# A change to a kernel

A Trainium2 kernel in raw Bass. Each change is traced through the code before it is run; then its result is given, and at the end why.

## The inputs

From the reference program:

~~~python
kernel_name = 'mk_xattn_ffn_d2_seqx_r8_412e62'
~~~

The reference program's inputs, by name, type and shape:

~~~text
x: float32 [8, 128, 256]
ctx_2048: float32 [8, 128, 256]
L0_xattn_encoding: float32 [2, 1, 1, 256, 8]
L0_xattn_Wq: float32 [128, 128]
L0_xattn_bq: float32 [128]
L0_xattn_Wk: float32 [128, 128]
L0_xattn_bk: float32 [128]
L0_xattn_Wv: float32 [128, 128]
L0_xattn_bv: float32 [128]
L0_xattn_Wm: float32 [128, 128]
L0_xattn_bm: float32 [128]
L0_ffn_router_weight: float32 [16, 256]
L0_ffn_e_bias: float32 [16]
L0_ffn_w_up: float32 [16, 256, 128]
L0_ffn_w_down: float32 [16, 128, 256]
L0_ffn_shared_up: float32 [256, 512]
L0_ffn_shared_down: float32 [512, 256]
L1_xattn_Wq: float32 [256, 256]
L1_xattn_Wk: float32 [256, 256]
L1_xattn_Wv: float32 [256, 256]
L1_ffn_W: float32 [256, 256]
L1_ffn_bias: float32 [256]
L1_ffn_rw1: float32 [64, 256]
L1_ffn_rb1: float32 [64]
L1_ffn_rw2: float32 [32, 64]
L1_ffn_rb2: float32 [32]
L1_ffn_A: float32 [16, 16, 256]
L1_ffn_B: float32 [16, 256, 16]
L1_ffn_gates: float32 [16]
~~~

## The kernel

This version passes the check below. Parts that the changes do not touch are left out, as marked.

~~~python
import itertools
import math
from contextlib import ExitStack
import numpy as np
import concourse.bass as bass
from concourse import mybir
F32 = mybir.dt.float32
BF16 = mybir.dt.bfloat16
I32 = mybir.dt.int32
ALU = mybir.AluOpType
ACT = mybir.ActivationFunctionType
AX_X = mybir.AxisListType.X
P = 128
NB = 8
D = 256
HD = 8
LN_EPS = 1e-5
RMS_EPS = 1e-6
SCALE = HD ** -0.5
TERMS = 6
ROWS = 64
MAX_ROW = 46
VROW = 40
QUADS = 4
SETS = 3
PAIRS = 8
NE = 16
INTER = 128
SHARED = 512
NCH = NE + SHARED // INTER
TOK = NB * P
HALF = TOK // 2
RH = 64
# ... lines 34 to 56 left out
def build(nc, t, out):
    with ExitStack() as ctx:
        def sb(name, shape, dt=F32):
            return ctx.enter_context(nc.sbuf_tensor(name, shape, dt))
        def sem(name):
            return ctx.enter_context(nc.semaphore(name))
        psum = ctx.enter_context(nc.psum_tensor("psum", [P, 8, 512], F32))
# ... lines 64 to 70 left out
        xn = [sb(f"xn{i}", [P, D]) for i in range(2)]
# ... lines 72 to 90 left out
        vt = [sb(f"vt{i}", [P, 2, 16, VROW]) for i in range(2)]
# ... lines 92 to 102 left out
        xnT = low_flat[:, 0:2 * TOK].rearrange("p (f n) -> p f n", f=2)
# ... lines 104 to 111 left out
        before = sb("before", [P, P], BF16)
# ... lines 113 to 115 left out
        earlier = sb("earlier", [P, 4, 4])
# ... lines 117 to 137 left out
        xT1 = sb("xT1", [P, 2, P])
        sq = sb("sq", [P, 2 * D])
# ... lines 140 to 152 left out
        nrb1 = sb("nrb1", [2 * RH, 2])
        eh = sb("eh", [2 * RH, HALF // 2])
        zh = sb("zh", [2 * RH, HALF // 2])
# ... lines 156 to 168 left out
        misc_full = sem("misc_full")
        misc_free = sem("misc_free")
        st_full = sem("st_full")
        exp_done = sem("exp_done")
        pv_done = sem("pv_done")
# ... lines 174 to 207 left out
        eh_done = sem("eh_done")
        wide_done = sem("wide_done")
# ... lines 210 to 213 left out
        x_copied = sem("x_copied")
# ... lines 215 to 245 left out
        stacked_v = sem("stacked_v")
# ... lines 247 to 262 left out
        def misc(u):
            return psum[:, 4 + (u % 3 if u < A_END else u % 2), :]
# ... lines 265 to 281 left out
        def tile_w(n, t_):
            at = 2 * (n % 2) + t_
# ... lines 284 to 293 left out
        def gather_buf(b, k):
            at = (2 * b + k) * D + (2 * b + k >= NB) * (NCH - NE) * INTER
# ... lines 296 to 331 left out
        for use_ in PROLOGUE:
            PRO_AT[use_] = N_PRO
            N_PRO += banks_of(use_)
        A_AT, A_END = {}, N_PRO
        for b_ in range(NB):
# ... lines 337 to 340 left out
        def first_use(start, uses, steps, flags, b):
            if isinstance(b, int):
                return start + sum(count(uses, steps, flags, x) for x in range(b))
            per = count(uses, steps, flags, 1)
            return start + count(uses, steps, flags, 0) - per + per * b
        CHUNK = NCH // 4
        FFN_IN = 16 * (2 * 4 + 2)
        B_EARLY = 6
# ... lines 349 to 358 stand in the diff
            return B_END + C_PRO.index((kind, b)) + 1
# ... lines 360 to 408 stand in the diff
            return ((0, 1, 2, 3), (4, 5), (6, 7))[n]
        def dh_cols(n):
            return (slice(0, 2 * P), slice(0, P), slice(P, 2 * P))[n]
        def xt_bank(b):
            return psum[:, 4 + b % 2, :]
        wm_bank, lg_bank, rank_bank = psum[:, 6, 0:D], psum[:, 7, 0:NB * NE], psum[:, 6, 0:P + NE]
# ... lines 415 to 433 left out
        def take_third(eng, par, tens=slice(0, 2)):
# ... lines 435 to 588 left out
        def _(pe):
# ... lines 590 to 676 left out
            def a_use(use, bank, u):
                kind, b = use[0:2]
                late = any(u == A_AT["v+wm", x] + 3 for x in range(NB - 1))
# ... lines 680 to 700 left out
            for b in range(NB):
                for spot in range(2 * PAIRS):
                    step = spot // 2
# ... lines 704 to 715 left out
            def transposes(blocks, bank):
                for n, blk in enumerate(blocks):
                    last = nc.tensor.transpose(bank[:, n * P:(n + 1) * P], blk, eye[:])
                last.then_inc(misc_full, 1)
# ... lines 720 to 815 left out
            for n in range(2 * N_SHARED):
# ... lines 817 to 819 left out
                if n in (3, 4):
# ... lines 821 to 827 stand in the diff
            def d_use(kind, n, bank):
                if kind == "dxT":
                    pe.wait_ge(xn_ready, 3 * NB + n + 1)
                    transposes([d_xn(n)[:, f * P:(f + 1) * P] for f in range(2)], bank)
# ... lines 832 to 838 stand in the diff
                            last = nc.tensor.matmul(bank[RH * (i % 2):RH * (i % 2) + RH, at:at + P], w1[:, f, :],
                                                    xnT[:, f, b * P:(b + 1) * P], start=(f == 0), stop=(f == 1))
                    last.then_inc(misc_full, 1)
                else:
                    pe.wait_ge(silu_done, 1 + 2 * n)
                    for j in range(4):
# ... lines 845 to 864 stand in the diff
                elif kind == "qT":
                    transposes([qkn[:, 0, f * P:(f + 1) * P] for f in range(2)], bank)
                elif kind == "v":
# ... lines 868 to 870 left out
                    last.then_inc(misc_full, 1)
# ... lines 872 to 874 left out
            def scores_c(b, k):
                par = b % SETS
                pe.wait_ge(exp_done, NB * PAIRS + b * C_STEPS + k)
                if k == 0:
                    for half in range(2):
                        pe.wait_ge(keys_c[par][half], 16 * (b // SETS + 1))
                        if b:
# ... lines 882 to 889 stand in the diff
                            at, rows = 2 * pp + ch, slice(ROWS * s, ROWS * s + ROWS)
                            last = nc.tensor.matmul(exp_buf(k)[:, s, at * P:(at + 1) * P],
# ... lines 892 to 895 left out
            def pv_c(b, par, k):
                pe.wait_ge(exp_done, NB * PAIRS + b * C_STEPS + k + 2)
                if k % 2 == 0:
                    pe.wait_ge(pv_free, NB + 2 * b + k // 2 + 1)
                v = vt[par][:].rearrange("m a h r -> m (a h) r")
                for pp in range(2):
                    for j in range(4):
                        h = 4 * pp + j
                        at = 4 * (j % 2) + 2 * pp + j // 2
                        g = 2 * (k % 2) + pp
                        last = nc.tensor.matmul(pv_bank(k // 2)[32 * j:32 * j + 32, g * P:(g + 1) * P],
                                                v[:, 8 * k + h, 8:40], prob[k % 2][:, at * P:(at + 1) * P],
                                                start=True, stop=True)
                last.then_inc(pv_done, 1)
# ... lines 910 to 959 left out
            def place_queries(part, made):
                pe.wait_ge(made, NB + 1)
                for g, kp in itertools.product(range(4), range(2)):
                    rows = slice(32 * g, 32 * g + 32)
                    last = nc.tensor.matmul(psum[:, 4 + g, kp * D:(kp + 1) * D],
                                            place[rows, part, 16 * kp:16 * kp + 16, :].rearrange("c l t -> c (l t)"),
                                            parts[0][rows, 0, part, :], start=(part == 0 and kp == 0), stop=(part == 2),
                                            skip_group_check=True)
# ... lines 968 to 974 stand in the diff
            pe.wait_ge(relu_done, 3 * N_SHARED)
            pro_use("xT", 1)
            pro_use("q", 1)
            pe.wait_ge(misc_free, pro_gone("q", 0))
            pe.wait_ge(y_out, TILE_PAIRS)
            pro_use("qT", 0)
# ... lines 981 to 983 left out
            place_queries(1, mid_done)
# ... lines 985 to 1031 stand in the diff
                if b >= 2:
                    pe.wait_ge(wt_done, b - 1)
                    pe.wait_ge(result, min(b - 1, N_RAW))
                pe.wait_ge(wxa_done, b + 1)
                for f in range(2):
                    last = nc.tensor.transpose(psum[:, 6 + b % 2, f * P:(f + 1) * P], wxa[b % 4][:, f * P:(f + 1) * P],
                                               eye[:])
                last.then_inc(wt_full, 1)
            def delta(b):
                pe.wait_ge(wt_done, b + 1)
                for f in range(2):
# ... lines 1043 to 1071 stand in the diff
                    flip_wxa(b + 1)
                delta(b)
        @block.scalar
        def _(act):
            def exps(b, k):
                act.wait_ge(st_full, b * PAIRS + k + 1)
                nc.scalar.activation(prob[(b * PAIRS + k) % 3][:], exp_buf(k).rearrange("p a n -> p (a n)"), ACT.Exp,
                                     scale=SCALE).then_inc(exp_done, 1)
            def first_parts(b):
# ... lines 1081 to 1083 left out
                nc.scalar.copy(parts[b % 2][:, :, 0, :], qk[:]).then_inc(hi_done, 1)
            def second_parts(b):
                act.wait_ge(rest_done, b + 1)
                nc.scalar.copy(parts[b % 2][:, :, 1, :], qk_rest[:]).then_inc(mid_done, 1)
            def take_values(b):
                u = A_AT["v+wm", b - 1]
                act.wait_ge(misc_full, u + 1)
                if b >= 2:
                    act.wait_ge(pv_done, QUADS * (b - 1))
# ... lines 1093 to 1126 left out
            def activate(c, g):
# ... lines 1128 to 1130 left out
                nc.scalar.activation(rel[n % 2][:, 0:width], psum[:, n % 2, 0:width], ACT.Relu).then_inc(relu_done, 1)
# ... lines 1132 to 1141 left out
            def square_keys(p):
                act.wait_ge(k_full, p + 1)
                nc.scalar.activation(k_squares(p), psum[:, p, :], ACT.Square).then_inc(k_squared, 1)
                nc.scalar.copy(k_flat(p), psum[:, p, :]).then_inc(k_raw, 1)
# ... lines 1146 to 1151 left out
            def keys_mid(p):
                act.wait_ge(k_rest, p + 1)
                nc.scalar.copy(k_parts(p)[:, :, 1, :], qk_rest[:]).then_inc(k_mid, 1)
# ... lines 1155 to 1174 left out
            for n in range(TILE_PAIRS):
                if n + 1 < TILE_PAIRS:
                    take_weights(n + 1)
                wide = len(tiles_of(n)) * P
                act.wait_ge(u_full, n + 1)
                nc.scalar.activation(rel[n % 2][:, 0:wide], psum[:, n % 2, 0:wide], ACT.Relu).then_inc(r_done, 1)
                act.wait_ge(r_done, n + 1)
                nc.scalar.activation(act2[n % 2][:, 0:wide], rel[n % 2][:, 0:wide], ACT.Square).then_inc(s_done, 1)
# ... lines 1183 to 1191 left out
            def squares(b, full, bank):
                act.wait_ge(misc_full, full)
                nc.scalar.activation(sq[:, 0:D], bank[:, 0:D], ACT.Square).then_inc(sq_done, 1)
            def guess_roots(b):
                act.wait_ge(ss_ready, b + 1)
                nc.scalar.activation(log_s[:], ss[b % 2][:], ACT.Ln, bias=eps_v[:, b:b + 1], scale=1.0
                                     ).then_inc(log_done, 1)
                act.wait_ge(log_done, 2 * b + 1)
                nc.scalar.activation(guess[b % 2][:, 0, :], log_s[:], ACT.Exp, bias=lead[:], scale=-0.5
                                     ).then_inc(log_done, 1)
                act.wait_ge(log_done, 2 * b + 2)
                nc.scalar.activation(guess[b % 2][:, 1, :], guess[b % 2][:, 0, :], ACT.Square).then_inc(guessed, 1)
            def first_parts_c(full, bank, par, gone):
                act.wait_ge(misc_full, full)
                if gone == 0:
                    act.wait_ge(placed, 4)
                elif gone is not None:
                    act.wait_ge(parts_c[par], gone * 48)
                nc.scalar.copy(parts[par][:, 0, 0, :], bank[:, 0:D]).then_inc(hi_done, 1)
# ... lines 1211 to 1216 stand in the diff
                               ).then_inc(stacked_a, 1)
            def pro_split(b):
                act.wait_ge(parts_out[b], parts_count(NB - 2 + b))
                first_parts_c(pro_full("qT", b), pro_bank("qT", b), b, None)
                second_parts_c(pro_gone("qT", b), b)
            squares(0, pro_full("q", 0), pro_bank("q", 0))
            guess_roots(0)
            squares(1, pro_full("q", 1), pro_bank("q", 1))
            pro_split(0)
            guess_roots(1)
# ... lines 1227 to 1248 stand in the diff
                nc.scalar.activation(ln_log[:, blocks], ln_v[:, blocks], ACT.Ln).then_inc(ln_step, 1)
                act.wait_ge(ln_step, 3 * j + 1)
                nc.scalar.activation(ln_g[:, 0, blocks], ln_log[:, blocks], ACT.Exp, bias=lead[:], scale=-0.5
                                     ).then_inc(ln_step, 1)
                act.wait_ge(ln_step, 3 * j + 2)
                nc.scalar.activation(ln_g[:, 1, blocks], ln_g[:, 0, blocks], ACT.Square).then_inc(ln_step, 1)
# ... lines 1255 to 1309 stand in the diff
            take_wxa(1)
            gap_exp(1)
# ... lines 1312 to 1314 left out
        def _(pool):
            steps = Steps(pool, pool_step)
            def rotate(ready):
                pool.wait_ge(misc_free, ready)
# ... lines 1319 to 1325 left out
            def negate(ready, half):
                pool.wait_ge(misc_free, ready)
# ... lines 1328 to 1335 left out
            nc.gpsimd.memset(vt[1][:], 0.0).then_inc(init, 1)
# ... lines 1337 to 1366 left out
            for b in range(NB):
# ... lines 1368 to 1371 left out
                if b + 3 < NB:
                    rotate(A_AT["k", b + 3] + 1)
                    rest(b + 3, (b + 3) % 2)
                    if b + 4 < NB:
                        pool.wait_ge(misc_free, PRO_AT["q", 2] + 1 if b == 0 else A_AT["q", b + 2] + 1)
# ... lines 1377 to 1426 left out
            for b in range(NB):
                pool.wait_ge(xn_ready, 3 * NB + b + 1)
# ... lines 1429 to 1435 stand in the diff
        def _(dve):
            steps = Steps(dve, dve_step)
            def rsqrt(o, var, scale, eps, n, work=None):
                v, a = work or (rs_v[:, 0:n], rs_a[:, 0:n])
                steps.then(nc.vector.tensor_scalar(v, var, scale * ROOT_GAIN ** 2,
# ... lines 1441 to 1474 left out
            def factors(ten, bank):
# ... lines 1476 to 1479 left out
                last.then_inc(misc_free, 1)
# ... lines 1481 to 1483 left out
            def row_max(pair, s, bank):
                half, p4 = pair // 4, pair % 4
                nc.vector.tensor_reduce(mx[:, half, :, 4 * s + p4:4 * s + p4 + 1],
                                        bank.rearrange("n (b m) -> n b m", b=2), AX_X, ALU.max).then_inc(misc_free, 1)
            def take_maxT(half, bank):
                nc.vector.tensor_copy(mT[:, half, :], bank.bitcast(BF16)[0:24, 0:D]).then_inc(misc_free, 1)
# ... lines 1490 to 1493 left out
            def flip(b):
                dve.wait_ge(pv_done, b * QUADS + QUADS)
# ... lines 1496 to 1713 left out
            def take_turned(n):
                dve.wait_ge(t_full, n + 1)
                nc.vector.tensor_copy(tile_xT(n), psum[:, 6 + n % 2, :]).then_inc(t_done, 1)
            def take_tile_y(n):
# ... lines 1718 to 1720 left out
                nc.vector.tensor_copy(used(tile_y(n), n), used(psum[:, 2 + n % 2, :], n)).then_inc(y_out, 1)
            def add_experts(first, n):
                for b in range(first, first + n):
                    dve.wait_ge(gathered[b], 32)
                for k in range(2):
                    for b in range(first, first + n):
                        last = nc.vector.scalar_tensor_tensor(
                            out=xall[:, b, :], in0=gather_buf(b, k), scalar=weight[:, k, b:b + 1], in1=xall[:, b, :],
                            op0=ALU.mult, op1=ALU.add)
                    steps.then(last)
            def attend_norm(first, n, added=False):
                if not added:
                    add_experts(first, n)
                steps.then(bn_stats_of(first, n))
                for b in range(first, first + n):
                    last = nc.vector.bn_aggr(mv[:, b, :], stats[:, b, :])
                steps.then(last)
                steps.then(nc.vector.tensor_scalar(eps_v[:, first:first + n], mv[:, first:first + n, 1],
                                                   HD * RMS_EPS, HD * RMS_EPS * LN_EPS, ALU.mult, ALU.add))
            def center(b, par):
                nc.vector.tensor_scalar(xn[par][:], xall[:, b, :], mv[:, b, 0:1], None, ALU.subtract
                                        ).then_inc(xn_ready, 1)
# ... lines 1743 to 1748 left out
            def scale_keys(p):
                dve.wait_ge(k_raw, p + 1)
                nc.vector.tensor_tensor(heads(k_flat(p)), heads(k_flat(p)), rope_ab[:, 0, 0, 64 * p:64 * p + 64
                                        ].unsqueeze(2).broadcast_to((P, 64, HD)), ALU.mult).then_inc(k_scaled, 1)
# ... lines 1753 to 1762 left out
            def scale_queries(b, bank):
# ... lines 1764 to 1769 left out
                nc.vector.tensor_tensor(heads(qkn[:, 0]), heads(bank[:, 0:D]),
                                        rs[:].unsqueeze(2).broadcast_to((P, 32, HD)), ALU.mult).then_inc(misc_free, 1)
            def c_use(kind, par, bank, b):
                if kind == "xT":
                    nc.vector.tensor_copy(xT1[:], bank[:, 0:D].rearrange("p (f n) -> p f n", f=2)
# ... lines 1775 to 1785 stand in the diff
                    dve.wait_ge(lo_done, NB + b)
                    if b == 0:
                        dve.wait_ge(k_lo, CTX_PAIRS)
                    nc.vector.tensor_tensor(qk_rest[:, 0, :], bank[:, 0:D], parts[par][:, 0, 0, :], ALU.subtract
                                            ).then_inc(misc_free, 1)
                elif kind == "v":
                    nc.vector.tensor_copy(vt[par][:].rearrange("m a h r -> m (a h) r")[:, :, 8:16],
                                          bank[:, 0:D].rearrange("m (h d) -> m h d", d=HD)).then_inc(misc_free, 1)
                else:
                    nc.vector.tensor_tensor(rows_of(b), bank[:, 0:D], rows_of(b), ALU.add).then_inc(misc_free, 1)
            def divide_c(b, i):
                dve.wait_ge(pv_done, NB * QUADS + b * C_STEPS + 2 * (i + 1))
# ... lines 1798 to 1807 left out
            def c_pro(use):
                dve.wait_ge(misc_full, pro_full(*use))
                c_use(use[0], use[1] % 2, pro_bank(*use), use[1])
            def stack_placed(g):
                dve.wait_ge(placed, g + 1)
                nc.vector.tensor_copy(qstk[0][:, 2 * g:2 * g + 2, :].rearrange("p k n -> p (k n)"), psum[:, 4 + g, :]
                                      ).then_inc(stacked_v, 1)
# ... lines 1815 to 1836 left out
            attend_norm(1, 1)
            center(1, 1)
            sum_squares(0)
            c_pro(("xT", 1))
            scale_queries(0, pro_bank("q", 0))
# ... lines 1842 to 1859 stand in the diff
                for b in range(first, first + n):
                    last = nc.vector.bn_aggr(mv[:, b, :], stats[:, b, :])
                steps.then(last)
                nc.vector.tensor_scalar(ln_v[:, blocks], mv[:, blocks, 1], float(HD), HD * LN_EPS, ALU.mult, ALU.add
                                        ).then_inc(ln_ready, 1)
            def ln_roots(j, first, n):
                blocks = slice(first, first + n)
                dve.wait_ge(ln_step, 3 * j + 3)
                steps.then(nc.vector.tensor_tensor(rs_a[:, blocks], ln_v[:, blocks], ln_g[:, 1, blocks], ALU.mult))
                steps.then(nc.vector.scalar_tensor_tensor(out=rstd[:, blocks], in0=rs_a[:, blocks], scalar=3 * HD / KAPPA,
# ... lines 1870 to 1896 stand in the diff
                nc.vector.tensor_tensor(top_i[:, 0:4], top[1][:, 0:4], top[0][:, 0:4], ALU.subtract
                                        ).then_inc(gap_done, 1)
            def weights_of(c):
                h0, h1 = hot[0][:, 0:4, :], hot[1][:, 0:4, :]
                dve.wait_ge(egap_done, c + 1)
                steps.then(nc.vector.tensor_scalar(top[0][:, 0:4], top_i[:, 0:4], 1.0, None, ALU.add))
                steps.then(nc.vector.reciprocal(top[0][:, 0:4], top[0][:, 0:4]))
                steps.then(nc.vector.tensor_tensor(top[1][:, 0:4], top_i[:, 0:4], top[0][:, 0:4], ALU.mult))
# ... lines 1905 to 1965 stand in the diff
                nc.vector.tensor_tensor(wxa[b % 4][:].rearrange("p (e r) -> p e r", e=NE),
                                        src[:, D:2 * D].rearrange("p (e r) -> p e r", e=NE),
                                        spread(comb[:, b, :], NE, D // NE), ALU.mult).then_inc(wxa_done, 1)
            def finish(b):
# ... lines 1970 to 1996 stand in the diff
    half, p4, s, d = np.meshgrid(np.arange(2), np.arange(4), np.arange(2), np.arange(HD), indexing="ij")
# ... lines 1998 to 2000 left out
    k_, s_, d_ = np.meshgrid(np.arange(PAIRS), np.arange(2), np.arange(HD), indexing="ij")
# ... lines 2002 to 2032 left out
    for s_ in range(2):
# ... lines 2034 to 2052 left out
~~~

## The check

Each version is built for the chip and then run in the instruction-level simulator with its race detector on. The run must end, and the outputs must be finite and agree with the reference within bounds. A version can fail by a data race, a semaphore race, a deadlock, NaN or inf, wrong values, a read of memory that it has not written, or a refusal by the build. The simulator fills memory that was never written with NaN and refuses most reads of bytes that still belong to an earlier tile. The race detector takes semaphore waits and drains, with what follows from them, as order. Queue order serves between TensorE's matmuls and transposes, except in the row-tile case below; on another engine it does not order a compute instruction's write after an earlier compute instruction's read, whatever the distance. It also counts as data races, when nothing orders them, two engines on one PSUM bank and 32-partition quadrant, reads included; two matmuls from different row tiles of one tiling mode into one bank and quadrant; and two Pool instructions in which different Q7 cores both read or both write the same 16 partitions, the cores being counted from each operand's start partition. A wait on an engine's compute instruction covers its earlier compute instructions. Most reads of SBUF or PSUM bytes last written under another tensor's name are refused, padding included.

## Change 1, to the kernel above

~~~diff
--- before.py
+++ after.py
@@ -349,10 +349,9 @@
         N_SHARED = NCH - NE
         SHARED_OF = ((0, 4), (4, 2), (6, 2))
         B_END = A_END
-        C_PRO = [("v", 0), ("xT", 0), ("q", 0), ("xT", 1), ("q", 1), ("qT", 0), ("qT", 1), ("xT", 2), ("q", 2)]
-        C_GONE = [("v", 0), ("xT", 0), ("xT", 1), ("q", 0), ("qT", 0), ("q", 1), ("qT", 1), ("xT", 2), ("q", 2)]
-        C_BANK = {("v", 0): 4, ("xT", 0): 5, ("q", 0): 6, ("xT", 1): 0, ("q", 1): 1, ("qT", 0): 2, ("xT", 2): 3,
-                  ("qT", 1): 2, ("q", 2): 4 + (B_END + 8) % 2}
+        C_PRO = [("v", 0), ("xT", 0), ("q", 0), ("xT", 1), ("q", 1), ("qT", 0), ("qT", 1)]
+        C_GONE = [("v", 0), ("xT", 0), ("xT", 1), ("q", 0), ("qT", 0), ("q", 1), ("qT", 1)]
+        C_BANK = {("v", 0): 4, ("xT", 0): 5, ("q", 0): 6, ("xT", 1): 0, ("q", 1): 1, ("qT", 0): 2, ("qT", 1): 2}
         def pro_bank(kind, b):
             return psum[:, C_BANK[kind, b], :]
         def pro_full(kind, b):
@@ -360,49 +359,45 @@
         def pro_gone(kind, b):
             return B_END + C_GONE.index((kind, b)) + 1
         C_STEPS = 4
-        AHEAD = {"v": 1, "o": -1, "xT": 3, "q": 3, "qT": 2}
-        D_EARLY = {(5, 5): ("dxT", 0), (5, 7): ("dxT", 1), (6, 1): ("dxT", 2), (6, 3): ("wide", 0), (6, 5): ("dxT", 3),
-                   (6, 7): ("dh", 0), (7, 1): ("wide", 1), (7, 3): ("dlg", 0), (7, 5): ("wide", 2)}
-        def c_uses(spot, o, m, t, pqk, late):
-            u = [("v",)] if m and spot == 0 else []
-            u += [("qT",)] if t and spot == 3 else []
-            u += [("o",)] if o and spot == 4 else []
-            u += [("xT",)] if pqk and spot == 5 else []
-            u += [("q",)] if pqk and spot == 7 else []
-            u += [D_EARLY[late, spot]] if (late, spot) in D_EARLY else []
-            return u
-        def c_flags(b):
-            return b > 0, b < NB - 1, b < NB - 2, b < NB - 3, b * (b > 4)
-        def c_index(flags, use):
-            return [x for spot in range(2 * C_STEPS) for x in c_uses(spot, *flags)].index(use)
         C_FIRST = B_END + len(C_PRO)
-        def c_base(b):
-            return first_use(C_FIRST, c_uses, C_STEPS, c_flags, b)
-        D_USES = [("dxT", 4), ("dxT", 5), ("dxT", 6), ("o",), ("dh", 1), ("dxT", 7), ("dh", 2), ("dlg", 1), ("wide", 7)]
-        LATE = [(s_, *use_) for s_ in (5, 6, 7) for spot_ in range(2 * C_STEPS) for use_ in c_uses(spot_, *c_flags(s_))]
-        LATE += [(NB, *use_) for use_ in D_USES]
-        C_LATE = c_base(5)
-        def slot_of(*use):
-            return next(key for key in LATE if key[1:] == use)
-        def late_full(key):
-            return C_LATE + LATE.index(key) + 1
-        def late_bank(key):
-            return misc(C_LATE + LATE.index(key))
-        def by_act(key):
-            return key[1] in ("dxT", "wide")
-        def gone_v(key):
-            assert not by_act(key)
-            return C_LATE + len([x for x in LATE[:LATE.index(key) + 1] if not by_act(x)])
-        def gone_a(key):
-            assert by_act(key)
-            return len([x for x in LATE[:LATE.index(key) + 1] if by_act(x)])
+        D_EARLY = {(5, 7): [("dxT", 0), ("dxT", 1)], (6, 1): [("dxT", 2), ("dxT", 3)], (6, 3): [("dh", 0)],
+                   (6, 5): [("wide", 0)], (7, 1): [("dlg", 0)], (7, 3): [("wide", 1)], (7, 5): [("dxT", 4), ("dxT", 5)],
+                   (7, 7): [("wide", 2)]}
+        def c_uses(b, spot):
+            u = [("v", b + 1)] if spot == 0 and b + 1 < NB else []
+            if b == 0:
+                u += {1: [("xT", 2)], 3: [("q", 2)], 6: [("qT", 2)]}.get(spot, [])
+            u += [("qT", b + 2)] if spot == 3 and 0 < b < NB - 2 else []
+            u += [("o", b - 1)] if spot == 4 and b else []
+            u += [("xT", b + 3)] if spot == 5 and b + 3 < NB else []
+            u += [("q", b + 3)] if spot == 7 and b + 3 < NB else []
+            return u + D_EARLY.get((b, spot), [])
+        D_USES = [("o", 7), ("dxT", 6), ("dh", 1), ("dxT", 7), ("dh", 2), ("dlg", 1), ("wide", 7)]
+        USES = [use_ for b_ in range(NB) for spot_ in range(2 * C_STEPS) for use_ in c_uses(b_, spot_)] + D_USES
+        def full(*use):
+            return C_FIRST + USES.index(use) + 1
+        def bank_of(*use):
+            return misc(C_FIRST + USES.index(use))
+        def by_act(use):
+            return use[0] in ("dxT", "wide") and use != ("v", 1)
+        def gone_v(*use):
+            assert not by_act(use)
+            return C_FIRST + len([x for x in USES[:USES.index(use) + 1] if not by_act(x)])
+        def gone_a(*use):
+            assert by_act(use)
+            return len([x for x in USES[:USES.index(use) + 1] if by_act(x)])
+        def wait_gone(engine, use):
+            if by_act(use):
+                engine.wait_ge(x_copied, gone_a(*use))
+            else:
+                engine.wait_ge(misc_free, gone_v(*use))
         def d_xn(b):
-            return sq[:, (b - 6) * D:(b - 5) * D] if b >= 6 else xn[b % 2][:]
+            return sq[:, (b % 2) * D:(b % 2 + 1) * D] if b % 4 >= 2 else xn[b % 2][:]
         N_RAW = 3
         def raw(b):
             return prob[2][:, b * 2 * D:(b + 1) * 2 * D] if b < 2 else f32_of(qstk[2])[:, 0:2 * D]
         def wide_bank(b):
-            return late_bank((NB, "wide", 7)) if b == 7 else psum[:, b - N_RAW, :]
+            return bank_of("wide", 7) if b == 7 else psum[:, b - N_RAW, :]
         def delta_bank(b):
             return psum[:, 6 + b % 2, D:2 * D] if b < N_RAW else wide_bank(b)[:, 0:D]
         def dh_blocks(n):
@@ -821,7 +816,7 @@
                     pe.wait_ge(owner_ready, 1)
                     experts.extend(counted(mybir.EngineType.PE, 16 * (n - 3), min(16 * (n - 2), TILES)))
             def products_wide(b, bank):
-                pe.wait_ge(x_copied, gone_a(slot_of("dxT", b)))
+                pe.wait_ge(x_copied, gone_a("dxT", b))
                 for f in range(2):
                     last = nc.tensor.matmul(bank, xnT[:, f, b * P:(b + 1) * P], wd[:, f, :], start=(f == 0), stop=(f == 1))
                 return last
@@ -832,7 +827,7 @@
                 elif kind == "wide":
                     products_wide(n, bank).then_inc(misc_full, 1)
                 elif kind == "dh":
-                    pe.wait_ge(x_copied, gone_a(slot_of("dxT", dh_blocks(n)[-1])))
+                    pe.wait_ge(x_copied, gone_a("dxT", dh_blocks(n)[-1]))
                     for i, b in enumerate(dh_blocks(n)):
                         at = dh_cols(n).start + i // 2 * P
                         for f in range(2):
@@ -845,20 +840,21 @@
                         last = nc.tensor.matmul(bank[:, j * NE:(j + 1) * NE], eh[:, (j // 2) * P:(j // 2 + 1) * P],
                                                 w2[:, j % 2, :], start=True, stop=True)
                     last.then_inc(misc_full, 1)
-            def wait_bank(key):
-                i = LATE.index(key)
+            def wait_bank(use):
+                i = USES.index(use)
                 if i < 2:
-                    pe.wait_ge(misc_free, C_LATE + i - 1)
-                elif by_act(LATE[i - 2]):
-                    pe.wait_ge(x_copied, gone_a(LATE[i - 2]))
+                    pe.wait_ge(misc_free, C_FIRST + i - 1)
                 else:
-                    pe.wait_ge(misc_free, gone_v(LATE[i - 2]))
-            def c_use(kind, b, par, bank, x_taken):
+                    wait_gone(pe, USES[i - 2])
+            def c_use(kind, b, bank):
                 if kind == "xT":
                     pe.wait_ge(xn_ready, 2 * NB + b + 1)
-                    transposes([xn[par][:, f * P:(f + 1) * P] for f in range(2)], bank)
+                    transposes([xn[b % 2][:, f * P:(f + 1) * P] for f in range(2)], bank)
                 elif kind == "q":
-                    pe.wait_ge(misc_free, x_taken)
+                    if b < 2:
+                        pe.wait_ge(misc_free, pro_gone("xT", b))
+                    else:
+                        wait_gone(pe, ("xT", b))
                     for f in range(2):
                         last = nc.tensor.matmul(bank[:, 0:D], xT1[:, f, :], wc[:, f, 0:D], start=(f == 0), stop=(f == 1))
                     last.then_inc(misc_full, 1)
@@ -882,8 +878,9 @@
                             pe.wait_ge(queries_c[par][half], 16 * ((b + SETS - 1) // SETS))
                 if b == 0 and k < 2:
                     pe.wait_ge(stacked_a, k + 1)
-                    pe.wait_ge(stacked_v, k + 1)
-                    pe.wait_ge(misc_free, pro_gone("q", 1) if k == 0 else pro_gone("xT", 2))
+                    pe.wait_ge(misc_free, pro_gone("q", 1) if k == 0 else pro_gone("qT", 1))
+                if b == 0 and k % 2:
+                    pe.wait_ge(stacked_v, k // 2 + 1)
                 for pp in range(2):
                     for ch in range(2):
                         for s in range(2):
@@ -968,7 +965,7 @@
                     if part == 2 and kp == 1:
                         last.then_inc(placed, 1)
             def pro_use(kind, b):
-                c_use(kind, b, b % 2, pro_bank(kind, b), pro_gone("xT", b))
+                c_use(kind, b, pro_bank(kind, b))
             pro_use("v", 0)
             pro_use("xT", 0)
             pro_use("q", 0)
@@ -985,47 +982,22 @@
             place_queries(2, lo_done)
             pe.wait_ge(misc_free, pro_gone("q", 1))
             pro_use("qT", 1)
-            pro_use("xT", 2)
             pe.wait_ge(r_done, TILE_PAIRS)
             scores_c(0, 0)
-            pro_use("q", 2)
-            def slot_c(b0, i, shape):
-                b = b0 + 2 * i
-                o, m, t2, pqk, late = flags = c_flags(shape)
-                n = 0
+            def ring(*use):
+                wait_bank(use)
+                (d_use if use[0] in ("dxT", "wide", "dh", "dlg") else c_use)(*use, bank_of(*use))
+            for b in range(NB):
                 for spot in range(2 * C_STEPS):
                     step = spot // 2
                     if spot % 2:
-                        pv_c(b, b0 % 2, step)
+                        pv_c(b, b % 2, step)
                     elif step < C_STEPS - 1:
                         scores_c(b, step + 1)
-                    elif m:
+                    elif b + 1 < NB:
                         scores_c(b + 1, 0)
-                    for kind, *what in c_uses(spot, *flags):
-                        u = c_base(b) + n
-                        if late:
-                            key = (b, kind, *what)
-                            wait_bank(key)
-                            if what:
-                                d_use(kind, what[0], late_bank(key))
-                            else:
-                                c_use(kind, b + AHEAD[kind], 0, late_bank(key), 0)
-                            continue
-                        pe.wait_ge(misc_free, u - 1)
-                        c_use(kind, b + AHEAD[kind], (b0 + AHEAD[kind]) % 2, misc(c_base(b0) + n), u)
-                        n += 1
-            slot_c(0, 0, 0)
-            for b in range(1, 5):
-                slot_c(b, 0, 1)
-            for b in (5, 6, 7):
-                slot_c(b, 0, b)
-            def ring(*use):
-                key = (NB, *use)
-                wait_bank(key)
-                if use[0] == "o":
-                    c_use("o", NB - 1, 1, late_bank(key), 0)
-                else:
-                    d_use(*use, late_bank(key))
+                    for use in c_uses(b, spot):
+                        ring(*use)
             def wide(b):
                 products_wide(b, wide_bank(b)).then_inc(wide_done, 1)
             def flip_wxa(b):
@@ -1043,29 +1015,27 @@
                     last = nc.tensor.matmul(delta_bank(b), wxaT[b % 2][:, f, :], wb[:, f, :],
                                             start=(f == 0 and b < N_RAW), stop=(f == 1), skip_group_check=True)
                 last.then_inc(delta_done, 1)
-            ring("dxT", 4)
-            ring("dxT", 5)
-            ring("dxT", 6)
-            ring("o")
+            ring("o", 7)
             pe.wait_ge(exp_done, NB * (PAIRS + C_STEPS) + 1)
             wide(3)
+            ring("dxT", 6)
             ring("dh", 1)
-            wide(4)
             ring("dxT", 7)
             ring("dh", 2)
-            wide(5)
+            wide(4)
             ring("dlg", 1)
             pe.wait_ge(pv_free, 3 * NB + 2)
             flip_wxa(0)
             flip_wxa(1)
             delta(0)
             delta(1)
+            wide(5)
             wide(6)
             flip_wxa(2)
             flip_wxa(3)
             delta(2)
+            delta(3)
             ring("wide", 7)
-            delta(3)
             flip_wxa(4)
             for b in range(4, NB):
                 if b + 1 < NB:
@@ -1211,6 +1181,14 @@
             def second_parts_c(gone, par):
                 act.wait_ge(misc_free, gone)
                 nc.scalar.copy(parts[par][:, 0, 1, :], qk_rest[:, 0, :]).then_inc(mid_done, 1)
+            def take_xT_c(b):
+                act.wait_ge(misc_full, full("xT", b))
+                nc.scalar.copy(xT1[:], bank_of("xT", b)[:, 0:D].rearrange("p (f n) -> p f n", f=2)).then_inc(x_copied, 1)
+            def take_v_c(b):
+                act.wait_ge(misc_full, full("v", b))
+                act.wait_ge(pv_done, NB * QUADS + (b - 1) * C_STEPS)
+                nc.scalar.copy(vt[b % 2][:].rearrange("m a h r -> m (a h) r")[:, :, 8:16],
+                               bank_of("v", b)[:, 0:D].rearrange("m (h d) -> m h d", d=HD)).then_inc(x_copied, 1)
             def stack_placed(g):
                 act.wait_ge(placed, g + 1)
                 nc.scalar.copy(qstk[0][:, 2 * g:2 * g + 2, :].rearrange("p k n -> p (k n)"), psum[:, 4 + g, :]
@@ -1227,22 +1205,17 @@
             for g in (0, 2):
                 stack_placed(g)
             pro_split(1)
-            squares(2, pro_full("q", 2), pro_bank("q", 2))
-            guess_roots(2)
             def silu_exp(n):
-                key = slot_of("dh", n)
-                act.wait_ge(misc_full, late_full(key))
-                nc.scalar.activation(eh[:, dh_cols(n)], late_bank(key)[:, dh_cols(n)], ACT.Exp, bias=nrb1[:, 1:2], scale=-1.0
+                act.wait_ge(misc_full, full("dh", n))
+                nc.scalar.activation(eh[:, dh_cols(n)], bank_of("dh", n)[:, dh_cols(n)], ACT.Exp, bias=nrb1[:, 1:2], scale=-1.0
                                      ).then_inc(eh_done, 1)
             def take_dxT(b):
-                key = slot_of("dxT", b)
-                act.wait_ge(misc_full, late_full(key))
-                nc.scalar.copy(xnT[:, :, b * P:(b + 1) * P], late_bank(key)[:, 0:D].rearrange("p (f n) -> p f n", f=2)
+                act.wait_ge(misc_full, full("dxT", b))
+                nc.scalar.copy(xnT[:, :, b * P:(b + 1) * P], bank_of("dxT", b)[:, 0:D].rearrange("p (f n) -> p f n", f=2)
                                ).then_inc(x_copied, 1)
             def take_wide(b):
-                key = slot_of("wide", b)
-                act.wait_ge(misc_full, late_full(key))
-                nc.scalar.copy(raw(b), late_bank(key)).then_inc(x_copied, 1)
+                act.wait_ge(misc_full, full("wide", b))
+                nc.scalar.copy(raw(b), bank_of("wide", b)).then_inc(x_copied, 1)
             def guess_ln(j, first, n):
                 blocks = slice(first, first + n)
                 act.wait_ge(ln_ready, j + 1)
@@ -1255,55 +1228,66 @@
             def gap_exp(c):
                 act.wait_ge(gap_done, c + 1)
                 nc.scalar.activation(top_i[:, 0:4], top_i[:, 0:4], ACT.Exp).then_inc(egap_done, 1)
-            def slot_c(b0, i, shape):
-                b = b0 + 2 * i
-                o, m, t2, pqk, late = flags = c_flags(shape)
+            for b in range(NB):
                 for k in range(C_STEPS):
                     act.wait_ge(st_full, NB * PAIRS + b * C_STEPS + k + 1)
                     nc.scalar.activation(prob[k % 2][:], exp_buf(k).rearrange("p a n -> p (a n)"), ACT.Exp,
                                          scale=SCALE).then_inc(exp_done, 1)
-                    if shape == 5 and k == 3:
-                        guess_ln(0, 0, 4)
-                        take_dxT(0)
-                    if shape == 6 and k == 0:
-                        take_dxT(1)
-                    if shape == 6 and k == 1:
-                        take_dxT(2)
-                    if shape == 6 and k == 2:
-                        take_wide(0)
-                    if shape == 6 and k == 3:
-                        take_dxT(3)
-                    if shape == 7 and k == 0:
-                        silu_exp(0)
-                    if shape == 7 and k == 1:
-                        take_wide(1)
-                    if shape == 7 and k == 3:
-                        take_wide(2)
-                        gap_exp(0)
-                    if t2 and k == 0 and shape:
-                        squares(b + 2, c_base(b), misc(c_base(b0) - 1))
-                        guess_roots(b + 2)
-                    if t2 and k == 2:
-                        n = c_index(flags, ("qT",))
-                        first_parts_c(c_base(b) + n + 1, misc(c_base(b0) + n), b0 % 2, (b0 + 1) // 2)
-                    if t2 and k == 3:
-                        second_parts_c(c_base(b) + c_index(flags, ("qT",)) + 1, b0 % 2)
-            slot_c(0, 0, 0)
-            for b in range(1, 5):
-                slot_c(b, 0, 1)
-            for b in (5, 6, 7):
-                slot_c(b, 0, b)
+                    if k == 0:
+                        if b == 1:
+                            second_parts_c(gone_v("qT", 2), 0)
+                        if 0 < b < NB - 2:
+                            squares(b + 2, full("q", b + 2), bank_of("q", b + 2))
+                            guess_roots(b + 2)
+                        if b == 6:
+                            take_dxT(0)
+                            take_dxT(1)
+                        if b == 7:
+                            guess_ln(1, 4, 2)
+                    if k == 1:
+                        if b + 1 < NB and by_act(("v", b + 1)):
+                            take_v_c(b + 1)
+                        if b == 6:
+                            take_dxT(2)
+                            take_dxT(3)
+                        if b == 0 and by_act(("xT", 2)):
+                            take_xT_c(2)
+                    if k == 2:
+                        if b == 0:
+                            squares(2, full("q", 2), bank_of("q", 2))
+                            guess_roots(2)
+                        if b == 5:
+                            guess_ln(0, 0, 4)
+                        if 0 < b < NB - 2:
+                            first_parts_c(full("qT", b + 2), bank_of("qT", b + 2), b % 2, (b + 1) // 2)
+                        if b == 6:
+                            silu_exp(0)
+                        if b == 7:
+                            take_wide(1)
+                    if k == 3:
+                        if b == 0:
+                            first_parts_c(full("qT", 2), bank_of("qT", 2), 0, 0)
+                        elif b < NB - 2:
+                            second_parts_c(gone_v("qT", b + 2), b % 2)
+                        if b + 3 < NB and by_act(("xT", b + 3)):
+                            take_xT_c(b + 3)
+                        if b == 6:
+                            take_wide(0)
+                        if b == 7:
+                            take_dxT(4)
+                            take_dxT(5)
+                            gap_exp(0)
+                            take_wide(2)
             def take_wxa(b):
                 act.wait_ge(wt_full, b + 1)
                 if b >= 2:
                     act.wait_ge(delta_done, b - 1)
                 nc.scalar.copy(wxaT[b % 2][:], psum[:, 6 + b % 2, 0:D].rearrange("p (f n) -> p f n", f=2)
                                ).then_inc(wt_done, 1)
-            guess_ln(1, 4, 3)
-            for b in range(4, 7):
-                take_dxT(b)
+            guess_ln(2, 6, 1)
+            guess_ln(3, 7, 1)
+            take_dxT(6)
             silu_exp(1)
-            guess_ln(2, 7, 1)
             take_dxT(7)
             silu_exp(2)
             take_wxa(0)
@@ -1429,7 +1413,7 @@
                 last = nc.gpsimd.tensor_tensor(xall[:, b, :], xall[:, b, :], rows[:, 4 * NE:4 * NE + D], ALU.add)
                 if b < N_RAW:
                     steps.then(last)
-                    pool.wait_ge(x_copied, gone_a(slot_of("wide", b)))
+                    pool.wait_ge(x_copied, gone_a("wide", b))
                     last = nc.gpsimd.tensor_tensor(xall[:, b, :], xall[:, b, :], raw(b)[:, 0:D], ALU.add)
                 last.then_inc(based, 1)
         @block.vector
@@ -1775,11 +1759,12 @@
                                           ).then_inc(misc_free, 1)
                 elif kind == "q":
                     sum_squares(b)
-                    if b == 2:
-                        attend_norm(3, 1)
-                    elif 3 <= b < 7:
+                    if b < 7:
                         attend_norm(b + 1, 1)
                         center(b + 1, (b + 1) % 2)
+                    else:
+                        dve.wait_ge(misc_free, gone_v("o", 3))
+                        ln_stats(0, 4)
                     scale_queries(b, bank)
                 elif kind == "qT":
                     dve.wait_ge(hi_done, NB + b + 1)
@@ -1842,18 +1827,16 @@
             add_shared(2)
             sum_squares(1)
             c_pro(("qT", 0))
+            add_experts(2, 1)
             scale_queries(1, pro_bank("q", 1))
-            add_experts(2, 1)
-            c_pro(("qT", 1))
             for g in (1, 3):
                 stack_placed(g)
+            c_pro(("qT", 1))
             attend_norm(2, 1, added=True)
             center(2, 0)
-            c_pro(("xT", 2))
-            c_pro(("q", 2))
-            def late_wait(key):
-                dve.wait_ge(misc_full, late_full(key))
-                return late_bank(key)
+            def filled(*use):
+                dve.wait_ge(misc_full, full(*use))
+                return bank_of(*use)
             def ln_stats(first, n):
                 blocks = slice(first, first + n)
                 steps.then(bn_stats_of(first, n))
@@ -1870,27 +1853,26 @@
                                                           in1=ln_g[:, 0, blocks], op0=ALU.subtract, op1=ALU.mult,
                                                           reverse0=True))
             def ln_normalize(b):
-                if 2 <= b < 6:
-                    dve.wait_ge(misc_full, late_full(slot_of("dxT", b - 2)))
+                if b >= 4:
+                    dve.wait_ge(misc_full, full("dxT", b - 4))
                 nc.vector.tensor_scalar(d_xn(b), xall[:, b, :], mv[:, b, 0:1], rstd[:, b:b + 1], ALU.subtract, ALU.mult
                                         ).then_inc(xn_ready, 1)
             def silu(n):
-                key, at = slot_of("dh", n), dh_cols(n)
+                at = dh_cols(n)
                 dve.wait_ge(eh_done, n + 1)
-                nc.vector.tensor_scalar(zh[:, at], late_bank(key)[:, at], nrb1[:, 0:1], None, ALU.add
+                nc.vector.tensor_scalar(zh[:, at], bank_of("dh", n)[:, at], nrb1[:, 0:1], None, ALU.add
                                         ).then_inc(misc_free, 1)
                 steps.then(nc.vector.tensor_scalar(eh[:, at], eh[:, at], 1.0, None, ALU.add))
                 steps.then(nc.vector.reciprocal(eh[:, at], eh[:, at]))
                 nc.vector.tensor_tensor(eh[:, at], eh[:, at], zh[:, at], ALU.mult).then_inc(silu_done, 1)
             def picks(n):
-                key = slot_of("dlg", n)
-                bank = late_wait(key)
+                bank = filled("dlg", n)
                 lg = sel_s[:, 0:4, :]
                 h0, h1 = hot[0][:, 0:4, :], hot[1][:, 0:4, :]
                 row = rows[:, NE:2 * NE].unsqueeze(1).broadcast_to((P, 4, NE))
                 nc.vector.tensor_tensor(lg, bank[:, 0:4 * NE].rearrange("p (b e) -> p b e", e=NE), row, ALU.add
                                         ).then_inc(misc_free, 1)
-                dve.wait_ge(misc_free, gone_v(key))
+                dve.wait_ge(misc_free, gone_v("dlg", n))
                 pick(h0, top[0][:, 0:4], lg, 4, NE)
                 drop(lg, h0)
                 pick(h1, top[1][:, 0:4], lg, 4, NE)
@@ -1905,61 +1887,41 @@
                 steps.then(nc.vector.tensor_tensor(h0, h0, spread(top[0][:, 0:4], 4, NE), ALU.mult))
                 steps.then(nc.vector.tensor_tensor(h1, h1, spread(top[1][:, 0:4], 4, NE), ALU.mult))
                 steps.then(nc.vector.tensor_tensor(comb[:, 4 * c:4 * c + 4, :], h0, h1, ALU.add))
-            def slot_c(b0, i, shape):
-                b = b0 + 2 * i
-                o, m, t2, pqk, late = flags = c_flags(shape)
-                if pqk and not b:
-                    center(b + 3, (b0 + 1) % 2)
-                n = 0
+            for b in range(NB):
                 for spot in range(2 * C_STEPS):
                     if spot in (3, 7):
                         divide_c(b, spot // 7)
-                    for kind, *what in c_uses(spot, *flags):
-                        if late:
-                            key = (b, kind, *what)
-                            if kind == "dh":
-                                pass
-                            elif kind == "dlg":
-                                picks(0)
-                            elif not by_act(key):
-                                if kind == "v":
-                                    dve.wait_ge(pv_done, NB * QUADS + b * C_STEPS)
-                                c_use(kind, (b0 + AHEAD[kind]) % 2, late_wait(key), b + AHEAD[kind])
-                            continue
-                        dve.wait_ge(misc_full, c_base(b) + n + 1)
-                        if kind == "v" and shape:
-                            dve.wait_ge(pv_done, NB * QUADS + b * C_STEPS)
-                        c_use(kind, (b0 + AHEAD[kind]) % 2, misc(c_base(b0) + n), b + AHEAD[kind])
-                        n += 1
-                    if shape == 5 and spot == 0:
-                        ln_stats(0, 4)
-                    if shape == 5 and spot == 4:
+                    if b == 5 and spot == 3:
                         ln_roots(0, 0, 4)
                         ln_normalize(0)
                         ln_normalize(1)
-                    if shape == 6 and spot == 0:
+                    if b == 7 and spot == 0:
+                        ln_roots(1, 4, 2)
+                        ln_normalize(4)
+                        ln_normalize(5)
+                    if b == 7 and spot == 3:
+                        weights_of(0)
+                    for kind, n in c_uses(b, spot):
+                        if by_act((kind, n)) or kind == "dh":
+                            continue
+                        if kind == "dlg":
+                            picks(n)
+                            continue
+                        if kind == "v" and b:
+                            dve.wait_ge(pv_done, NB * QUADS + b * C_STEPS)
+                        c_use(kind, n % 2, filled(kind, n), n)
+                    if b == 5 and spot == 4:
                         ln_normalize(2)
-                    if shape == 6 and spot == 2:
                         ln_normalize(3)
-                    if shape == 7 and spot == 1:
+                    if b == 6 and spot == 4:
                         silu(0)
-                    if shape == 7 and spot == 4:
-                        dve.wait_ge(misc_free, gone_v((7, "o")))
-                        ln_stats(4, 3)
-                        weights_of(0)
-                        ln_roots(1, 4, 3)
-                        for next_ in range(4, 7):
-                            ln_normalize(next_)
-            slot_c(0, 0, 0)
-            for b in range(1, 5):
-                slot_c(b, 0, 1)
-            for b in (5, 6, 7):
-                slot_c(b, 0, b)
+                        dve.wait_ge(misc_free, gone_v("o", 5))
+                        ln_stats(4, 2)
             def weigh(b):
                 if b >= N_RAW:
-                    dve.wait_ge(wide_done, b - N_RAW + 1) if b < 7 else dve.wait_ge(misc_full, late_full((NB, "wide", 7)))
+                    dve.wait_ge(wide_done, b - N_RAW + 1) if b < 7 else dve.wait_ge(misc_full, full("wide", 7))
                 else:
-                    dve.wait_ge(x_copied, gone_a(slot_of("wide", b)))
+                    dve.wait_ge(x_copied, gone_a("wide", b))
                 if b >= 4:
                     dve.wait_ge(wt_full, b - 3)
                 src = raw(b) if b < N_RAW else wide_bank(b)
@@ -1970,27 +1932,30 @@
                 dve.wait_ge(delta_done, b + 1)
                 dve.wait_ge(based, b + 1)
                 nc.vector.tensor_tensor(xall[:, b, :], delta_bank(b), xall[:, b, :], ALU.add).then_inc(result, 1)
-            weigh(0)
-            c_use("o", 1, late_wait((NB, "o")), NB - 1)
-            dve.wait_ge(misc_free, gone_v((NB, "o")))
+            dve.wait_ge(misc_free, gone_v("o", 6))
+            ln_stats(6, 1)
+            c_use("o", 1, filled("o", 7), 7)
+            dve.wait_ge(misc_free, gone_v("o", 7))
             ln_stats(7, 1)
-            weigh(1)
-            weigh(2)
-            ln_roots(2, 7, 1)
+            ln_roots(2, 6, 1)
+            ln_normalize(6)
+            ln_roots(3, 7, 1)
             ln_normalize(7)
             silu(1)
             silu(2)
-            weigh(3)
+            weigh(0)
+            weigh(1)
             picks(1)
             finish(0)
             finish(1)
             weights_of(1)
-            weigh(4)
+            for b in range(2, 6):
+                weigh(b)
             finish(2)
-            weigh(5)
             weigh(6)
+            finish(3)
             weigh(7)
-            for b in range(3, NB):
+            for b in range(4, NB):
                 finish(b)
 def layouts(inp):
     a = {k: np.asarray(v) for k, v in inp.items()}
~~~

### Trace

1. Hunks in order.
- Prologue tables: `("xT", 2)` and `("q", 2)` leave `C_PRO`, `C_GONE` and `C_BANK`.
- Slot tables: one `USES` list replaces `c_base`/`LATE`; `full`, `bank_of`, `gone_v`, `gone_a` and `wait_gone` index it; `d_xn` and `D_EARLY` change.
- PE: `wait_bank` for all ring uses; `stacked_v` waits move to odd k of block 0; new tail order.
- ACT: new per-k placement of `squares`, `first_parts_c`, `take_dxT`, `silu_exp`, `take_wide`; new helpers `take_xT_c`, `take_v_c`.
- Pool: only the name in the `x_copied` wait.
- DVE: prologue reordered, `center` moved, LN batches split 4/2/1/1, new loop, new tail.

2. The list by hand. Block 0 gives v1, xT2, q2, xT3, qT2, q3 (indices 0 to 5). Blocks 1 to 4 give v, qT, o, xT, q each (6 to 25). Block 5 gives v6, qT7, o4, dxT0, dxT1 (26 to 30). Block 6 gives v7 (31), dxT2 (32), dxT3 (33), dh0 (34), o5 (35), wide0 (36). `by_act` is true only for dxT and wide, so both new ACT helpers are never called.

3. Do the first ring writes hit banks still being read? `misc` gives bank 4 or 5. `place_queries` filled banks 4 to 7, and `stack_placed` reads 4 and 6 on ACT, 5 and 7 on DVE. Before v1, PE runs `scores_c(0, 1)`, which waits `stacked_a` 2 and `stacked_v` 1: banks 4, 6 and 5 are drained. The last, bank 7, is covered by `stacked_v` 2 in `scores_c(0, 3)`, ahead of `pv_c(0, 2)`. The tail's use of banks 6 and 7 after a `pv_free` wait suggests these are the pv banks; the definition is left out. `qT1` also left bank 2, by `pro_gone("qT", 1)`. This closes.

4. Is qkn complete when qT reads it? qT2 has index 4, so `wait_bank` waits for index 2, q2. qT3 has index 7 and waits for index 5, q3. Later blocks keep the same distance. The next `scale_queries` follows a filled q bank, which PE fills after that qT. Closed.

5. Is xT1 or xn overwritten early? DVE writes xT1 after `filled("xT", b)`, which follows q of b-1 in PE program order; the Trainium skill says matmuls complete in program order. `center(b + 1, ...)` in q of b follows the last reader of that parity, xT of b-1. The `xn_ready` count for xT3, 20, comes from q2's branch in DVE spot 3, ahead of xT3 at spot 5. No deadlock: ACT reaches `squares(2, ...)` after exp(0, 2), whose scores PE issued at spot 2.

6. Does pv of block b+1 see vt? v1 is index 0, and q2 at index 2 waits for it. v2 (6) is waited for by o0 (8). v7 (31) is waited for by dxT3 (33). The vt overwrite waits `pv_done` 32 + 4b. Covered.

7. Prologue split: second parts for qT2 run in block 1, k = 0, after `gone_v("qT", 2)`; DVE qT3 waits `lo_done` 11. `parts[0]` is guarded by `placed` 4 and later by `parts_c`. Pool's low-part lines are left out.

8. `gone_v` assumes DVE frees banks in `USES` order. Does it? Blocks 0 to 5 run in spot order with the copy inside the use loop, so yes. Block 6 differs: dh is skipped in that loop by `if by_act((kind, n)) or kind == "dh": continue`, and its `misc_free` increment comes from `silu(0)`.

9. Where is `silu(0)`? At `if b == 6 and spot == 4:`, placed after the `for kind, n in c_uses(b, spot)` loop. `c_uses(6, 4)` holds `("o", 5)`, so that loop first runs the o addition with `.then_inc(misc_free, 1)`. The DVE order is v7, o5, dh0, while the list order is v7, dh0, o5.

10. Values. Among indices 0 to 34, four are dxT, so `gone_v("dh", 0)` = C_FIRST + 31 and `gone_v("o", 5)` = C_FIRST + 32. After v7 the semaphore stands at C_FIRST + 30. The o5 increment makes it C_FIRST + 31 before silu has read dh0.

11. Who waits for C_FIRST + 31? `ring("wide", 0)` has index 36; `wait_bank` takes `USES[34]`, dh0, and calls `pe.wait_ge(misc_free, gone_v("dh", 0))`. Index 36 and 34 share parity, hence the same PSUM bank. So o5 alone releases PE to write all 512 columns there, over all partitions.

12. Could another wait hold PE? `products_wide` adds `x_copied` for dxT0, taken at ACT k = 0. `pv_c(6, 2)` waits exp(6, 2), which ACT issues before `silu_exp(0)`; its `pv_free` value 22 is met by earlier divides. o5's own bank wait is dxT3's copy. None of them covers `silu_exp(0)` or silu's read.

13. Readers at risk: ACT's `eh` Exp over `bank_of("dh", 0)`, and DVE's `zh` tensor_scalar, which additionally waits `eh_done`. The latter comes after o5 on DVE, with nothing ordering it before wide0. The Trainium skill's PSUM page says two engines on one bank and quadrant collide, and here the bytes are also overwritten.

14. Rest: in block 7 DVE runs `picks(0)` then o6, in list order. The tail runs o7, silu(1), silu(2), `picks(1)`, again in order. The DVE wait for `gone_v("o", 5)` sits after silu, so both increments have landed. Both increments come from DVE in order, so this is no semaphore race, and nothing stalls.

15. Forecast: the swapped release of dh0 and o5 leaves the wide0 matmuls unordered with the ACT and DVE reads of the dh bank. The missing order holds on every schedule; wrong values could only follow from it. A data race is expected.

Verdict before the run: it fails with a data race (chance of passing: 4 in 100).

### Result

The version failed with a data race.

~~~text
PsumBankConflict: PSUM bank conflict (core 0): PE WRITE(psum) and the earlier DVE READ(psum) both use PSUM bank 5, partitions 0-31, and nothing orders them: the earlier instruction is DVE instruction #588 and engine PE is only synchronized with DVE instructions through #587.
Prior Instruction I-6190 : DVE TensorScalarPtr wait:S[eh_done]>=1 out=[dt.float32@zh_set:[[256, 128], [1, 256]]] in=[dt.float32@psum_set+2560:[[4096, 128], [1, 256]], dt.float32@nrb1_set:[[2, 128], [1, 1]]] op0=AluOpType.add reverse0=False op1=AluOpType.bypass reverse1=False apply_transpose=False is_tensor_scalar_addr=False is_scalar_tensor_tensor=False is_tensor_tensor_scan=False negate_second_output=False  update:S[misc_free]++1
Current Instruction I-3371 :  PE Matmult wait:S[x_copied]>=1 out=[dt.float32@psum_set+2560:[[4096, 128], [1, 512]]] in=[dt.float32@wd_set:[[1024, 128], [1, 512]], dt.float32@low_set:[[13056, 128], [1, 128]]] start_tensor_calc=True stop_tensor_calc=False tile_size=(128, 128) tile_position=(0, 0) 
~~~

## Trying a fix

Steps 8 to 13 found this fault: `I-3371` is the first `wide0` matmul on bank 5, and `I-6190`, DVE instruction #588, is the `zh` read in `silu(0)`. PE is synchronized only through #587. `silu(0)` must precede `o5`. Separately, `gap_exp(0)` must precede `take_dxT(5)`, or `weights_of(0)` deadlocks.

~~~diff
--- before.py
+++ after.py
@@ -1275,7 +1275,7 @@
                             take_wide(0)
                         if b == 7:
+                            gap_exp(0)
                             take_dxT(4)
                             take_dxT(5)
-                            gap_exp(0)
                             take_wide(2)
             def take_wxa(b):
@@ -1902,4 +1902,6 @@
                     if b == 7 and spot == 3:
                         weights_of(0)
+                    if b == 6 and spot == 4:
+                        silu(0)
                     for kind, n in c_uses(b, spot):
                         if by_act((kind, n)) or kind == "dh":
@@ -1915,5 +1917,4 @@
                         ln_normalize(3)
                     if b == 6 and spot == 4:
-                        silu(0)
                         dve.wait_ge(misc_free, gone_v("o", 5))
                         ln_stats(4, 2)
~~~

DVE now frees `dh0` at C_FIRST + 31 and `o5` at C_FIRST + 32, as the list counts. `silu(0)` waits only for an Exp that needs neither. In block 7 the hidden cycle was `weights_of(0)`, `gap_exp(0)`, `take_dxT(5)`, PE's wait for `o6`, and DVE's `o6` behind `weights_of(0)`; the early `gap_exp(0)` needs only `picks(0)`. The tail's counts close by hand. Left-out lines and races in the part not yet run remain the risk. Chance of passing: 82 in 100.

The patched version passed the check.

The run confirms that both moved calls together pass; neither hunk was tested alone, so the deadlock was never seen, and the version was not run on a chip. It cures the release order and gives up the o5 add ahead of `silu(0)`. "`silu(0)` must precede `o5`" is too strong: by the code, listing dh0 after o5 in `D_EARLY`, with ACT's calls placed to match, would also do. "`gap_exp(0)` must precede `take_dxT(5)`" is too strong as well: by the code, `weights_of(0)` placed after o6 would also break the cycle. "needs only `picks(0)`" is false: at k = 3 `gap_exp(0)` also follows the exp of step 3 on ACT.

## Why change 1 failed

The rule comes from the code: `gone_v` is a position in `USES`, so it names a release only while DVE increments `misc_free` in that order. Before the change the list had wide0, o5, dh0, and `silu(0)` ran in block 7 before o6. The second rule, by the code alone, is that an engine's wait may not stand ahead of work that the signal it waits for depends on; before the change `weights_of(0)` came after o6. The Trainium skill's PSUM page says that two engines on one bank and quadrant at the same time raise an error and that the reader mostly gets wrong data. wide0 also overwrites the bytes, so a chip could go wrong when the accesses overlap in time, and also without overlap when wide0 writes before a read of dh0 (not run).

The trace in hindsight. The decisive work is in steps 8 to 11. Recounted: 35 entries up to dh0 less four dxT give 31, and o5 gives 32, as the trace states. Step 12 also holds: the waits of `pv_c(6, 2)` cover neither `silu_exp(0)` nor the `zh` read. Step 14 is false where it says that nothing stalls. In block 7 DVE runs `weights_of(0)` at spot 3, ahead of o6, and waits for `egap_done`; ACT issues `gap_exp(0)` only after `take_dxT(5)`; and PE's dxT5 (index 41) waits in `wait_bank` for o6 (index 39), which DVE has not reached. The run did not report that deadlock because the bank conflict in block 6 came first; the patched version issues `gap_exp(0)` ahead of `take_dxT(4)`. Step 3 rested on a guess about which banks are the pv banks, and step 7 left Pool's low-part lines unseen. The message does not name the ACT `eh` read of step 13, which the code leaves equally unordered in the failing version.

To carry over. When bank releases are counted on one semaphore from a list of uses, check after any reordering that the releasing engine's increments come in the list's order, especially for uses handled outside the common loop. Then follow each moved wait across the engines for a cycle, since the first fault reported can hide a deadlock behind it.
